# A change to a kernel

A Trainium2 kernel in Tile. Each change is traced through the code before it is run; then its result is given, and at the end why.

## The kernel

This version passes the check below.

~~~python
from contextlib import ExitStack
import concourse.bass as bass
import concourse.tile as tile
from concourse import mybir
from concourse.masks import make_identity
from concourse._compat import with_exitstack
F32 = mybir.dt.float32
AF = mybir.ActivationFunctionType
ALU = mybir.AluOpType
AX = mybir.AxisListType
P = 128
B = 32
NB = P // B
EPS = 1e-5
NEG_BIG = 1e10
SLOPE = 0.2
TINY = 1e-37
G = 2
STEP = 22.4
FILL = 11.0
LEAD = 5 * (STEP - FILL)
IO = 13
class Order:
    def __init__(self):
        self.todo = []
    def at(self, place, fn, *args):
        self.todo.append((place, len(self.todo), fn, args))
    def issue(self):
        for _, _, fn, args in sorted(self.todo, key=lambda t: t[:2]):
            fn(*args)
@with_exitstack
def gat_then_hypergraph_kernel(
    ctx: ExitStack,
    tc: tile.TileContext,
    x: bass.AP,
    adj: bass.AP,
    w0: bass.AP,
    b0: bass.AP,
    a_self: bass.AP,
    a_neigh: bass.AP,
    w1t: bass.AP,
    b1: bass.AP,
    gamma: bass.AP,
    beta: bass.AP,
    w2t: bass.AP,
    b2: bass.AP,
    out: bass.AP,
):
    nc = tc.nc
    N, C, F = x.shape
    H, _, U = w0.shape
    DH = w1t.shape[1]
    KF = F // P
    KH = DH // P
    HB = H // 2
    FB = HB * U
    QH = H // 4
    E = 2 * HB
    U1 = U + 1
    const = ctx.enter_context(tc.tile_pool(name="const", bufs=1))
    io = ctx.enter_context(tc.tile_pool(name="io", bufs=IO))
    wk = ctx.enter_context(tc.tile_pool(name="wk", bufs=2))
    dr = ctx.enter_context(tc.tile_pool(name="dr", bufs=2, space=bass.MemoryType.DRAM))
    gp = ctx.enter_context(tc.tile_pool(name="gp", bufs=2))
    sm = ctx.enter_context(tc.tile_pool(name="sm", bufs=4))
    ps = ctx.enter_context(tc.tile_pool(name="ps", bufs=4, space=bass.MemoryType.PSUM))
    pa = ctx.enter_context(tc.tile_pool(name="pa", bufs=1, space=bass.MemoryType.PSUM))
    ctx.enter_context(tc.manual_schedule())
    def psum(name):
        return ps.tile([P, 512], F32, tag="ps", name=name)
    def psum4(name):
        return pa.tile([P, 4, 512], F32, tag="pa", name=name)
    ident = const.tile([P, P], F32, name="ident")
    make_identity(nc, ident)
    neghalf = const.tile([P, 1], F32, name="neghalf")
    nc.gpsimd.memset(neghalf, -0.5)
    S = [dict() for _ in range(N)]
    SP = [dict() for _ in range(N // G)]
    def load_x(n):
        S[n]["xt"] = io.tile([P, F], F32, tag="xt", name=f"xt_{n}")
        nc.sync.dma_start(S[n]["xt"], x[n])
    def load_adj(g):
        s = SP[g]
        s["at"] = gp.tile([P, G, P], F32, tag="at", name=f"at_{g}")
        nc.sync.dma_start(s["at"], adj[g * G : (g + 1) * G].rearrange("n c e -> c n e"))
        s["w"] = gp.tile([P, G, P], F32, tag="w", name=f"w_{g}")
        nc.sync.dma_start(s["w"], adj[g * G : (g + 1) * G, 0, :].partition_broadcast(P))
    load_x(0)
    ROWS = (a_self, a_neigh, b0, b1, b2)
    rows = const.tile([1, 4 * F + DH], F32, name="rows")
    gb = const.tile([2 * KH, P], F32, name="gb")
    at_row = 0
    row_of = []
    for v in ROWS:
        flat = v.rearrange("h u -> (h u)") if len(v.shape) == 2 else v
        width = flat.shape[0]
        nc.scalar.dma_start(rows[:, at_row : at_row + width], flat.unsqueeze(0))
        row_of.append(at_row)
        at_row += width
    nc.scalar.dma_start(gb[0:KH], gamma.rearrange("(k p) -> k p", p=P))
    nc.scalar.dma_start(gb[KH : 2 * KH], beta.rearrange("(k p) -> k p", p=P))
    load_adj(0)
    w0_sb = const.tile([P, KF, 2, FB + E], F32, name="w0_sb")
    w1_sb = const.tile([P, KF, DH], F32, name="w1_sb")
    w2_sb = const.tile([P, KH, F], F32, name="w2_sb")
    def load_w0(k):
        for b in range(2):
            nc.sync.dma_start(
                w0_sb[:, k, b, 0:FB].rearrange("p (h u) -> p h u", h=HB),
                w0[b * HB : (b + 1) * HB, k * P : (k + 1) * P, :].rearrange(
                    "h p u -> p h u"
                ),
            )
    def load_w1():
        nc.sync.dma_start(w1_sb, w1t.rearrange("(k p) h -> p k h", p=P))
    def load_w2():
        nc.sync.dma_start(w2_sb, w2t.rearrange("(k p) o -> p k o", p=P))
    ones = const.tile([1, P], F32, name="ones")
    nc.vector.memset(ones, 1.0)
    b0_bc = const.tile([P, F], F32, name="b0_bc")
    b1_bc = const.tile([P, DH], F32, name="b1_bc")
    b2_bc = const.tile([P, F], F32, name="b2_bc")
    bw_bc = const.tile([P, F], F32, name="bw_bc")
    gbT = const.tile([P, 2 * KH], F32, name="gbT")
    gmean = const.tile([P, KH], F32, name="gmean")
    a_bc = [psum(f"a_bc_{t}") for t in range(2)]
    an_bc = wk.tile([P, F], F32, tag="h1", name="an_bc")
    def spread(out, at):
        nc.tensor.matmul(out, ones, rows[:, at : at + F], start=True, stop=True)
    def score_rows():
        for t in range(2):
            spread(a_bc[t], row_of[t])
        nc.scalar.copy(an_bc, a_bc[1])
    def score_weights(k):
        for t in range(2):
            prod = wk.tile([P, 2, FB], F32, tag=("v", "zT")[t], name=f"prod_{t}_{k}")
            (nc.vector, nc.gpsimd)[t].tensor_tensor(
                prod,
                w0_sb[:, k, :, 0:FB],
                (a_bc[0], an_bc)[t].rearrange("p (b c) -> p b c", b=2),
                ALU.mult,
            )
            nc.vector.tensor_reduce(
                w0_sb[:, k, :, FB + t * HB : FB + (t + 1) * HB],
                prod.rearrange("p b (h u) -> p b h u", u=U),
                AX.X,
                ALU.add,
            )
    def bias_rows(i, out):
        for q in range(out.shape[1] // F):
            t = psum(f"bias_{i}_{q}")
            spread(t, row_of[i] + q * F)
            nc.scalar.copy(out[:, q * F : (q + 1) * F], t)
    def turn_gb():
        t = psum("gb_ps")
        nc.tensor.transpose(t[:, 0 : 2 * KH], gb, ident[0 : 2 * KH, 0 : 2 * KH])
        nc.vector.tensor_copy(gbT, t[:, 0 : 2 * KH])
        nc.vector.tensor_scalar(gmean, gbT[:, 0:KH], 1.0 / DH, None, ALU.mult)
    EW = P + QH
    pads = []
    for i in range(2):
        pad = const.tile([P, 2 * EW], F32, name=f"pad_{i}")
        nc.vector.memset(pad, 0.0)
        nc.vector.memset(
            pad[:, 0:P].rearrange("p (q y) -> p q y", y=32)[:, :, QH : 2 * QH], 1.0
        )
        nc.vector.memset(
            pad[:, P : 2 * P].rearrange("p (q y) -> p q y", y=32)[:, :, 0:QH], 1.0
        )
        pads.append(pad)
    dh = const.tile([P, QH], F32, name="dh")
    iq = ident.rearrange("p (q y) -> p q y", y=32)
    for j in range(QH):
        nc.vector.tensor_reduce(
            dh[:, j : j + 1], iq[:, :, j : 2 * QH : QH], AX.XY, ALU.add
        )
    diag = const.tile([P, QH, P], F32, name="diag")
    nc.vector.tensor_copy(diag, dh.unsqueeze(2).to_broadcast([P, QH, P]))
    NF = 4
    feats = []
    for i in range(NF):
        t = const.tile([P, H, U1], F32, name=f"feats_{i}")
        nc.gpsimd.memset(t[:, :, U : U + 1], 1.0)
        feats.append(t)
    sw = {}
    def second_rows(key, ks):
        if 0 in ks:
            sw[key] = psum(f"{key}_ps")
        col = gbT[:, KH : 2 * KH] if key == "bw" else gmean
        for k in ks:
            nc.tensor.matmul(
                sw[key],
                col[:, k : k + 1].to_broadcast([P, P]),
                w2_sb[:, k],
                start=(k == 0),
                stop=(k == KH - 1),
            )
    def second_weights():
        nc.scalar.copy(bw_bc, sw["bw"])
        for k in range(KH):
            nc.vector.scalar_tensor_tensor(
                w2_sb[:, k], w2_sb[:, k], gbT[:, k : k + 1], sw["cm"], ALU.mult, ALU.subtract
            )
    def norm_stats(n, key, pieces):
        st = sm.tile([P, len(pieces), 6], F32, tag="st", name=f"st_{key}{n}")
        for j, piece in enumerate(pieces):
            nc.vector.bn_stats(st[:, j, :], piece)
        S[n]["st" + key] = st
    def norm_rstd(n, key):
        mv = sm.tile([P, 2], F32, tag="mv", name=f"mv_{key}{n}")
        nc.vector.bn_aggr(mv, S[n].pop("st" + key))
        ve = sm.tile([P, 1], F32, tag="ve", name=f"ve_{key}{n}")
        nc.gpsimd.tensor_scalar(ve, mv[:, 1:2], EPS, None, ALU.add)
        rstd = sm.tile([P, 1], F32, tag="rstd" + key, name=f"rstd_{key}{n}")
        nc.gpsimd.tensor_tensor(rstd, ve, neghalf, ALU.pow)
        S[n]["mv" + key], S[n]["rstd" + key] = mv, rstd
    def norm_relu(n, key, out, xt):
        mv, rstd = S[n].pop("mv" + key), S[n].pop("rstd" + key)
        nmr = sm.tile([P, 1], F32, tag="nmr" + key, name=f"nmr_{key}{n}")
        nc.gpsimd.tensor_scalar(nmr, mv[:, 0:1], -1.0, rstd, ALU.mult, ALU.mult)
        nc.scalar.activation(out, xt, AF.Relu, bias=nmr, scale=rstd)
    def send(n, key, rows, k):
        d = dr.tile([P, NB, k * B], F32, tag=key + "d", name=f"{key}d_{n}")
        S[n][key + "d"] = d
        nc.sync.dma_start(d, rows.rearrange("p b k y -> p b (k y)"))
    def fetch(n, key, k):
        d = S[n].pop(key + "d")
        m = wk.tile(
            [P, NB, k * B], F32, tag=key + "m", name=f"{key}m_{n}", bufs=1 + (key == "p")
        )
        S[n][key + "m"] = m
        for b in range(NB):
            nc.sync.dma_start(
                m[b * B : (b + 1) * B], d[:, b, :].rearrange("(a x) r -> x a r", x=B)
            )
    def turn(n, key, k, tag, bufs=2):
        S[n][tag] = wk.tile([P, k, P], F32, tag=tag, name=f"{tag}_{n}", bufs=bufs)
        nc.vector.transpose(
            S[n][tag].rearrange("p k (a x) -> p k a x", x=B),
            S[n].pop(key + "m").rearrange("p a (k y) -> p k a y", y=B),
        )
    def adj_masks(g):
        s = SP[g]
        s["neg"] = gp.tile([P, G, P], F32, tag="neg", name=f"neg_{g}")
        nc.gpsimd.tensor_scalar(s["neg"], s["at"], 1.0, NEG_BIG, ALU.subtract, ALU.mult)
        s["hm"] = gp.tile([P, G, P], F32, tag="hm", name=f"hm_{g}")
        nc.vector.tensor_scalar(s["hm"], s["at"], 0.0, None, ALU.not_equal)
        hw = s.pop("w")
        nc.vector.tensor_tensor(hw, s["hm"], hw, ALU.mult)
        deg = sm.tile([P, G], F32, tag="deg", name=f"deg_{g}")
        nc.vector.tensor_reduce(deg, hw, AX.X, ALU.add)
        pos = sm.tile([P, G], F32, tag="pos", name=f"pos_{g}")
        nc.vector.tensor_scalar(pos, deg, 0.0, None, ALU.is_gt)
        nc.vector.tensor_scalar(deg, deg, TINY, None, ALU.max)
        nc.vector.reciprocal(deg, deg)
        s["dn"] = gp.tile([P, G], F32, tag="dn", name=f"dn_{g}", bufs=8)
        nc.vector.tensor_tensor(s["dn"], deg, pos, ALU.mult)
    def adj_turn(g):
        s = SP[g]
        s["a_ps"] = psum(f"a_{g}")
        hm = s.pop("hm")
        for i in range(G):
            nc.tensor.transpose(s["a_ps"][:, i * P : (i + 1) * P], hm[:, i, :], ident)
    def adj_weigh(g):
        s = SP[g]
        a_v = s.pop("a_ps")[:, : G * P].rearrange("p (g c) -> p g c", g=G)
        s["hmT"] = gp.tile([P, G, P], F32, tag="hmT", name=f"hmT_{g}")
        nc.scalar.copy(s["hmT"], a_v)
        be = sm.tile([P, G], F32, tag="be", name=f"be_{g}")
        nc.vector.tensor_reduce(be, s["hmT"], AX.X, ALU.add)
        nc.vector.tensor_scalar(be, be, 1.0, None, ALU.max)
        nc.vector.reciprocal(be, be)
        s["hmb"] = gp.tile([P, G, P], F32, tag="hmb", name=f"hmb_{g}")
        for i in range(G):
            nc.vector.tensor_scalar(
                s["hmb"][:, i, :], s["hmT"][:, i, :], be[:, i : i + 1], None, ALU.mult
            )
    def adj_square(g):
        s = SP[g]
        s["k_ps"] = psum(f"k_{g}")
        hmT, hmb = s.pop("hmT"), s.pop("hmb")
        for i in range(G):
            nc.tensor.matmul(
                s["k_ps"][:, i * P : (i + 1) * P],
                hmT[:, i, :],
                hmb[:, i, :],
                start=True,
                stop=True,
            )
    def adj_keep(g):
        s = SP[g]
        s["kk"] = gp.tile([P, G, P], F32, tag="kk", name=f"kk_{g}", bufs=6)
        nc.scalar.copy(
            s["kk"].rearrange("p g c -> p (g c)"), s.pop("k_ps")[:, : G * P]
        )
    def relu_x(n):
        s = S[n]
        s["xn"] = wk.tile([P, NB, KF, B], F32, tag="xn", name=f"xn_{n}")
        norm_relu(
            n,
            "a",
            s["xn"].rearrange("p b k y -> p k b y"),
            s["xt"].rearrange("p (k b y) -> p k b y", k=KF, y=B),
        )
    def features(n):
        s = S[n]
        s["f"] = psum4(f"f_{n}")
        hT = s.pop("hT")
        for k in range(KF):
            for b in range(2):
                nc.tensor.matmul(
                    s["f"][:, b, 0 : FB + E],
                    hT[:, k, :],
                    w0_sb[:, k, b, :],
                    start=(k == 0),
                    stop=(k == KF - 1),
                )
    def keep_features(n):
        s = S[n]
        f = s.pop("f")
        pad = pads[n % 2]
        for t in range(2):
            nc.vector.tensor_copy(
                pad[:, t * EW : t * EW + P]
                .rearrange("p (b q y) -> p b q y", b=2, y=32)[:, :, :, 0:QH],
                f[:, 0:2, FB + t * HB : FB + (t + 1) * HB].rearrange(
                    "p b (q j) -> p b q j", j=QH
                ),
            )
        nc.vector.tensor_tensor(
            feats[n % NF].rearrange("p (b h) u -> p b h u", b=2)[:, :, :, 0:U],
            f[:, 0:2, 0:FB].rearrange("p b (h u) -> p b h u", u=U),
            b0_bc.rearrange("p (b h u) -> p b h u", b=2, u=U),
            ALU.add,
        )
    def turn_e(n):
        s = S[n]
        s["eT"] = psum(f"eT_{n}")
        pad = pads[n % 2]
        for t in range(2):
            nc.tensor.transpose(
                s["eT"][:, t * P : (t + 1) * P], pad[:, t * P : (t + 1) * P], ident
            )
    def keep_e(n):
        s = S[n]
        eT = s.pop("eT")
        s["lt"] = wk.tile([P, P], F32, tag="lt", bufs=1, name=f"lt_{n}")
        nc.scalar.copy(s["lt"], eT[:, 0:P])
        s["rt"] = wk.tile([P, QH, P], F32, tag="rt", bufs=1, name=f"rt_{n}")
        nc.vector.tensor_tensor(
            s["rt"], diag, eT[:, P : 2 * P].unsqueeze(1).to_broadcast([P, QH, P]), ALU.mult
        )
    def scores(n):
        s = S[n]
        s["d"] = psum4(f"d_{n}")
        lt, rt = s.pop("lt"), s.pop("rt")
        for q in range(4):
            rows = slice(32 * q, 32 * q + 2 * QH)
            nc.tensor.matmul(
                s["d"][:, q, 0 : QH * P],
                lt[rows, :],
                rt[rows].rearrange("k h j -> k (h j)"),
                start=True,
                stop=True,
            )
    def leaky(n):
        s = S[n]
        d = s.pop("d")[:, :, 0 : QH * P]
        s["sc"] = wk.tile([P, H, P], F32, tag="sc", name=f"sc_{n}")
        part = s["sc"].rearrange("p (q h) j -> p q (h j)", q=4)
        nc.scalar.mul(part, d, SLOPE)
        s["dp"] = d, part
    def leaky_max(n):
        d, part = S[n].pop("dp")
        nc.vector.tensor_tensor(part, d, part, ALU.max)
    def mask(n):
        s = S[n]
        neg = SP[n // G]["neg"][:, n % G : n % G + 1, :]
        nc.gpsimd.tensor_tensor(s["sc"], s["sc"], neg.to_broadcast([P, H, P]), ALU.add)
    def row_max(n):
        s = S[n]
        s["nmx"] = sm.tile([P, H], F32, tag="nmx", name=f"nmx_{n}")
        nc.vector.tensor_reduce(s["nmx"], s["sc"], AX.X, ALU.max, negate=True)
    def exps(n):
        s = S[n]
        nmx, sc = s.pop("nmx"), s.pop("sc")
        s["pp"] = wk.tile([P, NB, H, B], F32, tag="pp", name=f"pp_{n}")
        for h in range(H):
            nc.scalar.activation(
                s["pp"][:, :, h, :],
                sc[:, h, :].rearrange("p (b y) -> p b y", y=B),
                AF.Exp,
                bias=nmx[:, h : h + 1],
            )
    def attend(n):
        s = S[n]
        s["av"] = psum4(f"av_{n}")
        pT = s.pop("pT")
        for h in range(H):
            b, j = divmod(h, HB)
            nc.tensor.matmul(
                s["av"][:, b, j * U1 : (j + 1) * U1],
                pT[:, h, :],
                feats[n % NF][:, h, :],
                start=True,
                stop=True,
            )
    def add_attention(n):
        s = S[n]
        av = s.pop("av")[:, 0:2, 0 : HB * U1].rearrange("p b (h u) -> p b h u", u=U1)
        rsum = sm.tile([P, 2, HB], F32, tag="rsum", name=f"rsum_{n}")
        nc.vector.reciprocal(rsum, av[:, :, :, U])
        o = wk.tile([P, 2, HB, U], F32, tag="o", name=f"o_{n}", bufs=1)
        for b in range(2):
            nc.vector.scalar_tensor_tensor(
                o[:, b],
                av[:, b, :, 0:U],
                0.0,
                rsum[:, b, :].unsqueeze(2).to_broadcast([P, HB, U]),
                ALU.max,
                ALU.mult,
            )
        nc.gpsimd.tensor_tensor(
            s["xt"], s["xt"], o.rearrange("p b h u -> p (b h u)"), ALU.add
        )
    def relu_h(n):
        s = S[n]
        s["h1"] = wk.tile([P, F], F32, tag="h1", name=f"h1_{n}")
        norm_relu(n, "b", s["h1"], s["xt"])
    def first_conv(n):
        s = S[n]
        s["z"] = psum(f"z_{n}")
        for k in range(KF):
            nc.tensor.matmul(
                s["z"][:, k * P : (k + 1) * P],
                s["h1"][:, k * P : (k + 1) * P],
                SP[n // G]["kk"][:, n % G, :],
                start=True,
                stop=True,
            )
    def keep_z(n):
        s = S[n]
        s["zT"] = wk.tile([P, KF, P], F32, tag="zT", name=f"zT_{n}")
        nc.scalar.copy(s["zT"].rearrange("p k c -> p (k c)"), s.pop("z"))
    def residual(n):
        s = S[n]
        nc.gpsimd.tensor_tensor(s["xt"], s["xt"], s["h1"], ALU.add)
        nc.gpsimd.tensor_tensor(s["xt"], s["xt"], b2_bc, ALU.add)
    def hidden(n, q, part):
        s = S[n]
        if part == 0:
            s[f"u{q}"] = psum(f"u_{n}_{q}")
        for k in range(part * KF // 2, (part + 1) * KF // 2):
            nc.tensor.matmul(
                s[f"u{q}"],
                s["zT"][:, k, :],
                w1_sb[:, k, q * 512 : (q + 1) * 512],
                start=(k == 0),
                stop=(k == KF - 1),
            )
    def keep_hidden(n, q):
        s = S[n]
        cols = slice(q * 512, (q + 1) * 512)
        if q == 0:
            s["r"] = wk.tile([P, NB, KH, B], F32, tag="r", name=f"r_{n}")
        a = wk.tile([P, 512], F32, tag="a", name=f"a_{n}_{q}")
        nc.vector.scalar_tensor_tensor(
            a,
            s.pop(f"u{q}"),
            SP[n // G]["dn"][:, n % G : n % G + 1],
            b1_bc[:, cols],
            ALU.mult,
            ALU.add,
        )
        nc.scalar.activation(
            s["r"][:, :, q * 4 : (q + 1) * 4, :].rearrange("p b k y -> p k b y"),
            a.rearrange("p (k b y) -> p k b y", k=4, y=B),
            AF.Relu,
        )
    def outward(n, ks):
        s = S[n]
        if 0 in ks:
            s["vp"] = psum(f"v_{n}")
        for k in ks:
            nc.tensor.matmul(
                s["vp"],
                s["rT"][:, k, :],
                w2_sb[:, k, :],
                start=(k == 0),
                stop=(k == KH - 1),
            )
    def keep_v(n):
        s = S[n]
        s["v"] = wk.tile([P, F], F32, tag="v", name=f"v_{n}")
        s.pop("mvc")
        nc.vector.scalar_tensor_tensor(
            s["v"], s.pop("vp"), s.pop("rstdc"), bw_bc, ALU.mult, ALU.add
        )
    def second_conv(n):
        s = S[n]
        s["y"] = psum(f"y_{n}")
        nc.tensor.matmul(
            s["y"], SP[n // G]["kk"][:, n % G, :], s.pop("v"), start=True, stop=True
        )
    def finish(n):
        s = S[n]
        nc.vector.scalar_tensor_tensor(
            s["xt"],
            s.pop("y"),
            SP[n // G]["dn"][:, n % G : n % G + 1],
            s["xt"],
            ALU.mult,
            ALU.add,
        )
        nc.sync.dma_start(out[n], s.pop("xt"))
    order = Order()
    order.at(-30, score_rows)
    for k in range(KF):
        order.at(-40 + k, load_w0, k)
        order.at(-12 + k, score_weights, k)
    order.at(-12, bias_rows, 2, b0_bc)
    order.at(-11.5, turn_gb)
    order.at(-6, load_w1)
    order.at(9.5, bias_rows, 3, b1_bc)
    order.at(9.6, bias_rows, 4, b2_bc)
    order.at(9.7, load_w2)
    order.at(30.1, second_rows, "bw", range(4))
    order.at(34.1, second_rows, "bw", range(4, KH))
    order.at(38.1, second_rows, "cm", range(4))
    order.at(42.1, second_rows, "cm", range(4, KH))
    order.at(46, second_weights)
    for n in range(N):
        t = max(n * FILL, n * STEP - LEAD)
        if n % G == 0:
            g = n // G
            if g:
                order.at(t - 41, load_adj, g)
            order.at(t - 19.2, adj_masks, g)
            order.at(t - 10.8, adj_turn, g)
            order.at(t - 10.4, adj_weigh, g)
            order.at(t + 11.6, adj_square, g)
            order.at(t + 12.1, adj_keep, g)
        if n > 0:
            order.at(t - 34, load_x, n)
        order.at(t - 22, lambda n: norm_stats(n, "a", [S[n]["xt"]]), n)
        order.at(t - 21.5, norm_rstd, n, "a")
        order.at(t - 15.3, relu_x, n)
        order.at(t - 14.3, lambda n: send(n, "x", S[n].pop("xn"), KF), n)
        order.at(t - 11.3, lambda n: fetch(n, "x", KF), n)
        order.at(t - 4.6, lambda n: turn(n, "x", KF, "hT"), n)
        order.at(t, features, n)
        order.at(t + 3.6, keep_features, n)
        order.at(t + 6.2, turn_e, n)
        order.at(t + 6.5, keep_e, n)
        order.at(t + 8.2, scores, n)
        order.at(t + 8.9, leaky, n)
        order.at(t + 10.0, leaky_max, n)
        order.at(t + 11.3, mask, n)
        order.at(t + 13.7, row_max, n)
        order.at(t + 15.0, exps, n)
        order.at(t + 17.7, lambda n: send(n, "p", S[n].pop("pp"), H), n)
        order.at(t + 20.6, lambda n: fetch(n, "p", H), n)
        t += STEP
        order.at(t + 8.4, lambda n: turn(n, "p", H, "pT"), n)
        order.at(t + 15, attend, n)
        order.at(t + 16.7, add_attention, n)
        order.at(t + 19.4, lambda n: norm_stats(n, "b", [S[n]["xt"]]), n)
        order.at(t + 20.2, norm_rstd, n, "b")
        order.at(t + 21.3, relu_h, n)
        t += STEP
        order.at(t - 0.2, residual, n)
        order.at(t + 3.6, first_conv, n)
        order.at(t + 4.5, keep_z, n)
        order.at(t + 6.4, hidden, n, 0, 0)
        order.at(t + 8.8, hidden, n, 0, 1)
        order.at(t + 10.5, keep_hidden, n, 0)
        order.at(t + 12.0, hidden, n, 1, 0)
        order.at(t + 13.5, hidden, n, 1, 1)
        order.at(t + 15.2, keep_hidden, n, 1)
        order.at(t + 18.4, lambda n: send(n, "r", S[n]["r"], KH), n)
        order.at(
            t + 17.1,
            lambda n: norm_stats(
                n,
                "c",
                [
                    S[n]["r"][:, q * 2 : (q + 1) * 2].rearrange("p b k y -> p (b k y)")
                    for q in range(2)
                ],
            ),
            n,
        )
        order.at(t + 18, norm_rstd, n, "c")
        order.at(t + 21.5, lambda n: fetch(n, "r", KH), n)
        t += STEP
        order.at(t + 14.6, lambda n: turn(n, "r", KH, "rT", 3), n)
        order.at(t + 17, outward, n, range(6))
        t += STEP
        order.at(t + 4.4, outward, n, range(6, KH))
        order.at(t + 7.2, keep_v, n)
        order.at(t + 11.0, second_conv, n)
        order.at(t + 12.0, finish, n)
    order.issue()
def kernel(**inputs):
    import numpy as np
    import concourse.bacc as bacc
    from concourse.bass_utils import run_bass_kernel_spmd
    nc = bacc.Bacc("TRN2", target_bir_lowering=False, num_devices=1)
    given = [
        ("x", inputs["x"]),
        ("adj", inputs["adj"]),
        ("w0", inputs["L0_gnn_W"]),
        ("b0", inputs["L0_gnn_b"]),
        ("a_self", inputs["L0_gnn_a_self"]),
        ("a_neigh", inputs["L0_gnn_a_neigh"]),
        ("w1t", np.asarray(inputs["L1_gnn_W1"]).T),
        ("b1", inputs["L1_gnn_b1"]),
        ("gamma", inputs["L1_gnn_gamma"]),
        ("beta", inputs["L1_gnn_beta"]),
        ("w2t", np.asarray(inputs["L1_gnn_W2"]).T),
        ("b2", inputs["L1_gnn_b2"]),
    ]
    arrays, args = {}, []
    for name, a in given:
        a = np.ascontiguousarray(a)
        arrays[f"in_{name}"] = a
        args.append(
            nc.dram_tensor(
                f"in_{name}", a.shape, mybir.dt.from_np(a.dtype), kind="ExternalInput"
            ).ap()
        )
    out = nc.dram_tensor("out_0", arrays["in_x"].shape, F32, kind="ExternalOutput").ap()
    with tile.TileContext(nc) as tc:
        gat_then_hypergraph_kernel(tc, *args, out)
    r = run_bass_kernel_spmd(nc, [arrays], core_ids=[0])
    return r.results[0]["out_0"]
~~~

## The check

Each version is built for the chip and then run in the instruction-level simulator with its race detector on. The run must end, and the outputs must be finite and agree with the reference within bounds. A version can fail by a data race, a semaphore race, a deadlock, NaN or inf, wrong values, a read of memory that it has not written, or a refusal by the build. The simulator fills memory that was never written with NaN and refuses most reads of bytes that still belong to an earlier tile. Tile gives a tile its slot at its first write; tiles of one tag take their slots in the order in which the code first writes them, while other ready work may be reordered; a deadlock over slots is found when the kernel is built.

## Change 1, to the kernel above

~~~diff
--- before.py
+++ after.py
@@ -20,6 +20,7 @@
 FILL = 11.0
 LEAD = 5 * (STEP - FILL)
 IO = 13
+DIRECT = 4
 class Order:
     def __init__(self):
         self.todo = []
@@ -219,11 +220,20 @@
         nmr = sm.tile([P, 1], F32, tag="nmr" + key, name=f"nmr_{key}{n}")
         nc.gpsimd.tensor_scalar(nmr, mv[:, 0:1], -1.0, rstd, ALU.mult, ALU.mult)
         nc.scalar.activation(out, xt, AF.Relu, bias=nmr, scale=rstd)
+    def blocks(n, rows):
+        if n < DIRECT:
+            return rows.rearrange("p (k b y) -> p k b y", b=NB, y=B)
+        return rows.rearrange("p (b k y) -> p k b y", b=NB, y=B)
     def send(n, key, rows, k):
+        S[n][key + "r"] = rows
+        if n < DIRECT:
+            return
         d = dr.tile([P, NB, k * B], F32, tag=key + "d", name=f"{key}d_{n}")
         S[n][key + "d"] = d
-        nc.sync.dma_start(d, rows.rearrange("p b k y -> p b (k y)"))
+        nc.sync.dma_start(d, rows.rearrange("p (b c) -> p b c", b=NB))
     def fetch(n, key, k):
+        if n < DIRECT:
+            return
         d = S[n].pop(key + "d")
         m = wk.tile(
             [P, NB, k * B], F32, tag=key + "m", name=f"{key}m_{n}", bufs=1 + (key == "p")
@@ -234,7 +244,20 @@
                 m[b * B : (b + 1) * B], d[:, b, :].rearrange("(a x) r -> x a r", x=B)
             )
     def turn(n, key, k, tag, bufs=2):
+        rows = S[n].pop(key + "r")
         S[n][tag] = wk.tile([P, k, P], F32, tag=tag, name=f"{tag}_{n}", bufs=bufs)
+        if n < DIRECT:
+            for q in range(k // 4):
+                t = psum(f"{key}t_{n}_{q}")
+                for j in range(4):
+                    at = (q * 4 + j) * P
+                    nc.tensor.transpose(t[:, j * P : (j + 1) * P], rows[:, at : at + P], ident)
+                half = S[n][tag][:, q * 4 : (q + 1) * 4, :].rearrange("p k c -> p (k c)")
+                if q:
+                    nc.scalar.copy(half, t)
+                else:
+                    nc.vector.tensor_copy(half, t)
+            return
         nc.vector.transpose(
             S[n][tag].rearrange("p k (a x) -> p k a x", x=B),
             S[n].pop(key + "m").rearrange("p a (k y) -> p k a y", y=B),
@@ -295,11 +318,11 @@
         )
     def relu_x(n):
         s = S[n]
-        s["xn"] = wk.tile([P, NB, KF, B], F32, tag="xn", name=f"xn_{n}")
+        s["xn"] = wk.tile([P, F], F32, tag="xn", name=f"xn_{n}")
         norm_relu(
             n,
             "a",
-            s["xn"].rearrange("p b k y -> p k b y"),
+            blocks(n, s["xn"]),
             s["xt"].rearrange("p (k b y) -> p k b y", k=KF, y=B),
         )
     def features(n):
@@ -384,10 +407,10 @@
     def exps(n):
         s = S[n]
         nmx, sc = s.pop("nmx"), s.pop("sc")
-        s["pp"] = wk.tile([P, NB, H, B], F32, tag="pp", name=f"pp_{n}")
+        s["pp"] = wk.tile([P, H * P], F32, tag="pp", name=f"pp_{n}")
         for h in range(H):
             nc.scalar.activation(
-                s["pp"][:, :, h, :],
+                blocks(n, s["pp"])[:, h],
                 sc[:, h, :].rearrange("p (b y) -> p b y", y=B),
                 AF.Exp,
                 bias=nmx[:, h : h + 1],
@@ -462,7 +485,7 @@
         s = S[n]
         cols = slice(q * 512, (q + 1) * 512)
         if q == 0:
-            s["r"] = wk.tile([P, NB, KH, B], F32, tag="r", name=f"r_{n}")
+            s["r"] = wk.tile([P, DH], F32, tag="r", name=f"r_{n}")
         a = wk.tile([P, 512], F32, tag="a", name=f"a_{n}_{q}")
         nc.vector.scalar_tensor_tensor(
             a,
@@ -473,7 +496,7 @@
             ALU.add,
         )
         nc.scalar.activation(
-            s["r"][:, :, q * 4 : (q + 1) * 4, :].rearrange("p b k y -> p k b y"),
+            blocks(n, s["r"])[:, q * 4 : (q + 1) * 4],
             a.rearrange("p (k b y) -> p k b y", k=4, y=B),
             AF.Relu,
         )
@@ -520,15 +543,15 @@
         order.at(-12 + k, score_weights, k)
     order.at(-12, bias_rows, 2, b0_bc)
     order.at(-11.5, turn_gb)
-    order.at(-6, load_w1)
+    order.at(2, load_w1)
     order.at(9.5, bias_rows, 3, b1_bc)
     order.at(9.6, bias_rows, 4, b2_bc)
-    order.at(9.7, load_w2)
-    order.at(30.1, second_rows, "bw", range(4))
-    order.at(34.1, second_rows, "bw", range(4, KH))
-    order.at(38.1, second_rows, "cm", range(4))
-    order.at(42.1, second_rows, "cm", range(4, KH))
-    order.at(46, second_weights)
+    order.at(24, load_w2)
+    order.at(50.1, second_rows, "bw", range(4))
+    order.at(54.1, second_rows, "bw", range(4, KH))
+    order.at(58.1, second_rows, "cm", range(4))
+    order.at(62.1, second_rows, "cm", range(4, KH))
+    order.at(66, second_weights)
     for n in range(N):
         t = max(n * FILL, n * STEP - LEAD)
         if n % G == 0:
@@ -583,10 +606,7 @@
             lambda n: norm_stats(
                 n,
                 "c",
-                [
-                    S[n]["r"][:, q * 2 : (q + 1) * 2].rearrange("p b k y -> p (b k y)")
-                    for q in range(2)
-                ],
+                [S[n]["r"][:, q * 512 : (q + 1) * 512] for q in range(2)],
             ),
             n,
         )
~~~

### Trace

1. The diff in order.
 - `DIRECT = 4`: new constant, batches 0 to 3 take a new path.
 - `blocks(n, rows)`: new view helper over a flat row tile.
 - `send`: stores `S[n][key + "r"]`, returns early for n < 4; otherwise the DMA source is `rows.rearrange("p (b c) -> p b c", b=NB)`.
 - `fetch`: returns early for n < 4.
 - `turn`: pops `key + "r"`; for n < 4 it does TensorE transposes into tag `ps`, with copies into the `tag` tile.
 - `relu_x`, `exps`, `keep_hidden`: tiles `xn`, `pp`, `r` become flat 2-D, same bytes, written through `blocks`.
 - Places: `load_w1` -6 to 2, `load_w2` 9.7 to 24, `second_rows` 30.1..42.1 to 50.1..62.1, `second_weights` 46 to 66.
 - `norm_stats` "c": pieces become 512-column slices of the flat `r`.

2. Shapes. `spread` writes `[P, 512]` from F columns, so F = 512 and KF = 4. `rows` of width `4 * F + DH`, two `hidden` column blocks of 512 and `range(6, KH)` give DH = 1024, KH = 8. H is not printed; `pp` holds H blocks of 128. N is not printed either, but `IO = 13` buffers for `xt`, `dn` with 8 pair slots and a `LEAD` of five steps only make sense for N well above 4.

3. Direct path, n = 0, key "x". `blocks` gives `p (k b y) -> p k b y`, so `xn` is plain feature order. `turn` runs `k // 4` = 1 pass: four transposes of `rows[:, at : at + P]` into columns 0..511 of one bank, 2 KiB, then `nc.vector.tensor_copy`. The result `hT[feature, k, c]` is what `features` wants against `w0_sb[:, k, b, :]`. For "r", k = 8: two passes, the second copied by ScalarE. PSUM is legal for reading by both copy engines. The transposes are fp32 with unit step, and nothing accumulates. This path holds.

4. Do the new `ps` tiles exceed 4 slots? Starts are t = 0, 11, 22, 33, 44, 55, 77.4. During 50.1 to 66 `bw` is live, and `cm` from 58.1. At 59.4: `bw`, `cm`, `u1` of n = 0 (56.8 to 60.0) and `z` of n = 1: 4 live, with no other allocation before 60.0. At 63.8 the `p` turn of n = 3 adds one to `bw`, `cm`, `u0` of n = 1 (62.2 to 66.3): 4. Its second pass needs the first pass's slot, whose copy stands earlier in the code. At 92.8 the `r` turn of n = 1 meets `vp` of n = 0, `u1` of n = 3, `z` of n = 4: again 4, with the same ordering. No order-induced slot cycle appears here.

5. Are the moved weights in time? `load_w1` at 2 precedes the first `hidden` at 44.8 + 6.4 = 51.2. `load_w2` at 24 precedes `second_rows` at 50.1. `second_weights` at 66 precedes the first `outward` at 67.2 + 17 = 84.2 and `keep_v` at 96.8. `w2_sb` is scaled before its first use by `outward`, as required.

6. Keys: `turn` pops `key + "r"`, i.e. "xr", "pr", "rr", which `send` stored for every n before its early return. For "r" the plain `S[n]["r"]` remains, so the statistics at t + 17.1 read it. Its flat 512-column halves partition the 1024 values either way, and a mean and variance do not depend on the order. That closes.

7. Now the other branch of `blocks`, first used for n = 4: `return rows.rearrange("p (b k y) -> p b k y", b=NB, y=B)`. The old writers in `relu_x` and `keep_hidden` used `.rearrange("p b k y -> p k b y")`, which put k ahead of b. Does anything swap the axes afterwards? The callers are `blocks(n, s["xn"])`, `blocks(n, s["pp"])[:, h]` and `blocks(n, s["r"])[:, q * 4 : (q + 1) * 4]`. None does; all three treat axis 1 as k.

8. `relu_x(4)` at 44 - 15.3 = 28.7: output `[P, NB=4, KF=4, B=32]`, input `[P, KF=4, NB=4, B=32]`. The shapes agree since 4 = 4, so it builds, but element (k, b, y) lands at offset k*128 + b*32 + y. `send` then reads those rows as (b, c) with c = (k y). Block roles are swapped, so `hT` of batch 4 would be wrong.

9. `exps(4)` at 59.0: the view is `[P, 4, H, 32]`. `[:, 0]` is `[P, H, 32]`, whereas the input `sc[:, h, :]` is `[P, 4, 32]`. With H = 8 that is 256 against 128 elements per partition, and h = 4 indexes past an axis of 4. With H = 4 the shapes would coincide and only the layout would be wrong, so this step depends on H.

10. `keep_hidden(4, 0)` at 44 + 44.8 + 10.5 = 99.3 does not depend on H: `blocks(n, s["r"])` is `[P, 4, 8, 32]`, `[:, 0:4]` keeps all 1024 elements, and the input `a.rearrange("p (k b y) -> p k b y", k=4, y=B)` is `[P, 4, 4, 32]`, 512 elements. For q = 1, `[:, 4:8]` of an axis of 4 selects nothing or is out of range. An activation whose output and input counts differ is not a well-formed instruction.

11. When is that met? Views and instructions are formed while the kernel is traced, in `order.issue()`, before any simulation. Step 8's wrong layout would only show as values in a run that has to follow a successful build. The Trainium skill does not say how this shape check is worded.

12. Space: `xn`, `pp` and `r` keep 2 KiB, H*512 bytes and 4 KiB per partition; no growth.

13. Ranking. The direct path, the `ps` slots and the moved loads survive. The missing axis swap in the non-direct branch is certain for every batch from 4 on. It gives mismatched operand shapes in `keep_hidden`, and in `exps` when H = 8. The forecast is a refusal at build time; wrong values would be the alternative if mismatched shapes were let through.

Verdict before the run: the build refuses it (chance of passing: 4 in 100).

### Result

The version deadlocked.

~~~text
DeadlockException: Deadlock detected!
Tile r_3_1122 (needed by I-1125, InstActivation from kernel.py::498) is waiting for a slot of tag 'r' of pool 'wk' (bufs=2); all of that tag's slots are held by r_1_894, r_2_991.
Tile rt_1_0_1170 (needed by I-1171, InstMatmult from kernel.py::254) is waiting for a slot of tag 'ps' of pool 'ps' (bufs=4); all of that tag's slots are held by k_3_1134, u_3_1_1139, v_0_1074, z_4_1155.
If the tiles on a line above must be live at the same time, raise bufs= for their tag or give some of them another tag.
  line 653, in kernel: with tile.TileContext(nc) as tc:
~~~

## Trying a fix

`r_3`, first written in `keep_hidden(3, 0)` at 88.3, finds both `r` slots held by `r_1` and `r_2`. Formerly `send` read `r` last, at t + 63.2; the early return in `send` leaves that to `turn`, at t + 81.8, while `r_{n+2}` starts at t + 77.3. Freeing `r_1` needs `rt_1_0` at 92.8, which lacks a `ps` slot. Of its holders, `k_3` (89.5) and `z_4` (93.3) await ScalarE, stopped at I-1125; `u_3_1` and `v_0` are read by VectorE only at 93.0 and 96.8, behind the turn's copy. Three `r` slots cover the span, since `r_{n+3}` starts at t + 88.3. `rT` lives from t + 81.8 to t + 94.0, so two slots suffice and pay for it. `xn` and `pp` end before their second successors.

~~~diff
--- before.py
+++ after.py
@@ -486,5 +486,5 @@
         cols = slice(q * 512, (q + 1) * 512)
         if q == 0:
-            s["r"] = wk.tile([P, DH], F32, tag="r", name=f"r_{n}")
+            s["r"] = wk.tile([P, DH], F32, tag="r", name=f"r_{n}", bufs=3)
         a = wk.tile([P, 512], F32, tag="a", name=f"a_{n}_{q}")
         nc.vector.scalar_tensor_tensor(
@@ -614,5 +614,5 @@
         order.at(t + 21.5, lambda n: fetch(n, "r", KH), n)
         t += STEP
-        order.at(t + 14.6, lambda n: turn(n, "r", KH, "rT", 3), n)
+        order.at(t + 14.6, lambda n: turn(n, "r", KH, "rT"), n)
         order.at(t + 17, outward, n, range(6))
         t += STEP
~~~

`r_3` takes a third slot, so ScalarE goes on to `adj_keep` and `rt_1_0` gets `k_3`'s slot. In code order `ps` peaks at four live tiles, at 92.8 and 103.8 too. `r` gains 4 KiB per partition and `rT` gives up 4 KiB, so the total stays. `rT_{n+2}` starts at t + 103.8, after `outward` ends. The pattern `p (b k y) -> p k b y` already puts k first, so no layout fault should follow; a missed overlap remains the risk. Chance of passing: 90 in 100.

The patched version passed the check.

The pass confirms that the third `r` slot ends the deadlock and that two `rT` slots are enough for the build. It leaves open whether `rT` had to shrink, since no run tested either hunk alone, and the patched version was not run on a chip. The patch cures the fault and adds no ordering of its own. It gives up the third `rT` slot and no part of the change.

## Why change 1 failed

The deciding rule: tiles of one tag are first written in code order, a tile waits until a slot of its tag is released, which takes the last reader, and under `tc.manual_schedule()` what is written behind that first write on its engine waits too. Before the change that reader was the DMA in `send`, so `r` lived 7.9, from t + 55.3 to t + 63.2. Now it lives 26.5 for n < `DIRECT`, against 22 for two slots at the `FILL` spacing.

On a chip. The build stops while the instructions are being ordered, so no program exists and nothing reaches a chip.

The trace in hindsight. Step 7 quotes the helper rightly, but looks for an axis swap after it. The line `return rows.rearrange("p (b k y) -> p k b y", b=NB, y=B)` makes that swap itself, so k already stands ahead of b; steps 8, 9, 10 and 13, and the wrong layout that step 11 takes from step 8, rest on a fault that is not there. The patched version leaves that line untouched and passes.

Step 4 looked at `ps` alone. Its count of four at 92.8 leaves out `k_3`, allocated at 89.0 by `adj_square(3)`, which holds if the copy at 89.5 has run. That copy is a ScalarE instruction behind the `r_3` write at 88.3, so it had not. Step 4's conclusion that no slot cycle appears, and step 13's that the direct path and the `ps` slots survive, fall with it.

No step compared the life of `r` with its two slots. Step 6 checked that `S[n]["r"]` remains readable, and step 12 its bytes. Setting `order.at(t + 10.5, keep_hidden, n, 0)` against `order.at(t + 14.6, lambda n: turn(n, "r", KH, "rT", 3), n)` for batches 3 and 1 would have shown the write ahead of the release.

To carry over. When a change moves a tile's last reader later, compare its new life with the slots of its tag times the closest batch spacing, and list what is queued on the engine that would wait, including the copies that free PSUM slots.
